# A change to a kernel

A Trainium2 kernel in raw Bass. Each change is traced through the code before it is run; then its result is given, and at the end why.

## The inputs

From the reference program:

~~~python
kernel_name = 'mk_seq_postln_d2_jaxref_r8_804cb2'
~~~

The reference program's inputs, by name, type and shape:

~~~text
L0_attn_x: float32 [2, 1024, 256]
L0_attn_w_qkv: float32 [256, 768]
L0_attn_w_out: float32 [256, 256]
L0_attn_b_out: float32 [256]
L0_ffn_W_up: float32 [1024, 256]
L0_ffn_W_gate: float32 [1024, 256]
L0_ffn_W_down: float32 [256, 1024]
L1_attn_Wq: float32 [256, 256]
L1_attn_Wkv: float32 [256, 128]
L1_attn_Wo: float32 [256, 256]
L1_attn_bo: float32 [256]
L1_ffn_w_gate: float32 [1024, 256]
L1_ffn_w_up: float32 [1024, 256]
L1_ffn_w_down: float32 [256, 1024]
~~~

## The kernel

This version passes the check below. Parts that the changes do not touch are left out, as marked.

~~~python
from contextlib import ExitStack
import numpy as np
import concourse.bass as bass
from concourse import mybir
ALU = mybir.AluOpType
ACT = mybir.ActivationFunctionType
AX = mybir.AxisListType
F32 = mybir.dt.float32
F32R = mybir.dt.float32r
BF16 = mybir.dt.bfloat16
P = 128
B, T, D = 2, 1024, 256
TOK = B * T
NT = TOK // P
TB = T // P
KD = D // P
H, HD = 16, 16
HG = 4
NG = H // HG
N = B * NG
E = 1024
KE = E // P
CH = 512
NC = TOK // CH
RING = 4
CT = CH // P
WIN, GLOB = 32, 64
PARTS = 3
Q_PART = (0, 0, 0, 1, 1, 2)
K_PART = (0, 1, 2, 0, 1, 0)
NPAIR = len(Q_PART)
BUFS = 3
NPOS = 9
# ... lines 34 to 39 left out
class Layer:
    def __init__(self, index):
        self.index = index
        self.first_row = 0 if index == 0 else NPOS
        self.score_rows = self.first_row + NPAIR * HD
        self.rows = self.score_rows + 2
        self.key_sets = HG if index == 0 else 3
        self.kv_width = D if index == 0 else D // HG
# ... lines 48 to 51 left out
def score_steps(qt):
    i0 = qt * P
    turn = max(GLOB, i0 + WIN)
    steps = [("left", a, b, 0) for a, b in cut(GLOB, turn)]
# ... lines 56 to 58 left out
    return sorted(steps, key=lambda s: s[1] // CH)
# ... lines 60 to 70 left out
def plan(layer, late, scores, values, ends):
    units = list(range(HG * TB)) if scores else []
# ... lines 73 to 76 left out
    steps, given = [], 0
# ... lines 78 to 98 left out
    if ends:
        steps += [(what, k, 0) for what, k in tail]
    return steps
def with_preparation(steps, nq):
    at = {2: [("gather", 0), ("turn_attn", 0), ("copy_attn", 0), ("gather", 1)],
          4: [("project", 0), ("add", 0), ("turn_attn", 1), ("copy_attn", 1)],
          6: [("project", 1), ("add", 1), ("normalise", 0)],
          8: [("turn_x", 0), ("high", 0), ("low", 0), ("normalise", 1)],
          10: [("turn_x", 1), ("high", 1), ("low", 1)]}
    out = []
    for step in steps:
        out.append(step)
# ... lines 111 to 117 stand in the diff
    x_loaded = [sem(f"x_loaded{c}") for c in range(NC)] if i == 0 else None
    ident_loaded = sem("ident_loaded") if i == 0 else None
    const_loaded = sem("const_loaded") if i == 0 else None
# ... lines 121 to 124 left out
    xt_dve = sem("xt_dve" + tag)
    proj_full = sem("proj_full" + tag)
    part1 = sem("part1_done" + tag)
# ... lines 128 to 134 stand in the diff
    cw_step = sem("cw_step" + tag)
    xc_ready = sem("xc_ready" + tag)
    ones_set = sem("ones_set" + tag)
    abs_sum = sem("abs_sum" + tag)
    total = sem("abs_total" + tag)
# ... lines 140 to 154 stand in the diff
            xct = sb(st, "xct", [P, KD, TOK], F32)
            xc = sb(st, "xc", [P, CT, D], F32)
            vt = sb(st, "vt", [P, B, T + GLOB], F32)
            cw = sb(st, "cw", [P, 4, NT], F32)
            units = [(b, m, c) for b in range(B) for m in (KD, 0, 1) for c in range(2)]
            v_units = list(range(B))
        turns = [(c, s, k) for c in range(NC) for s in range(1 + i) for k in range(KD)]
        def is_q(m):
            return m < KD
        def rows_of(m):
            return P if i == 0 or is_q(m) else L.kv_width
# ... lines 166 to 171 stand in the diff
            order = [("qk", u) for u in range(len(units))]
            order[4:4] = [("v", 0)]
            order += [("v", 1)]
# ... lines 175 to 186 stand in the diff
                cols = slice(c * CH, (c + 1) * CH)
                if i == 0 or is_q(m):
# ... lines 189 to 201 stand in the diff
                nc.gpsimd.memset(K.ones[:], 1.0).then_inc(ones_set, 1)
                nc.gpsimd.memset(K.power[:], -0.5).then_inc(ones_set, 1)
                pool.wait_ge(x_loaded[NC - 1], 16)
                for j, wt in enumerate(dram.ffn[0]):
                    wt = wt.rearrange("(k p) n -> p k n", p=P)
                    pool.dma_start(wf[:, j, :].rearrange("p (k n) -> p k n", k=wt.shape[1]), wt
                                   ).then_inc(ffn_loaded[j], 16)
                pool.dma_start(K.identb[:], dram.identb).then_inc(const_loaded, 16)
                pool.dma_start(K.tri[:], dram.tri).then_inc(const_loaded, 16)
                pool.dma_start(K.band[:], dram.band).then_inc(const_loaded, 16)
                for j in range(2):
                    pool.dma_start(K.bias[:, j, :], dram.bias[j].to_broadcast((P, D))).then_inc(const_loaded, 16)
                pool.wait_ge(const_loaded, 16 * 5)
        @block.scalar
        def _(act):
            if i == 0:
                act.dma_start(w[:], dram.wq[0].rearrange("(k p) n -> p k n", p=P)).then_inc(w_loaded, 16)
            else:
                act.dma_start(w[:, :, 0:D], dram.wq[1].rearrange("(k p) n -> p k n", p=P)).then_inc(w_loaded, 16)
                act.dma_start(w[:, :, D:NW], dram.wkv.rearrange("(k p) n -> p k n", p=P)).then_inc(w_loaded, 16)
                act.wait_ge(cw_step, 1)
                nc.scalar.activation(cw[:, 1, :], cw[:, 0, :], ACT.Exp, scale=-1.0).then_inc(cw_step, 1)
            for n, (c, s, k) in enumerate(turns):
                if k == 0:
                    act.wait_ge(xt_full, n + 1)
                    dst = xct if s else xt
                    nc.scalar.copy(dst[:, k, c * CH:(c + 1) * CH], ps[:, n % 2, :]).then_inc(xt_act, 1)
# ... lines 229 to 235 stand in the diff
                    if i == 0:
                        b, c = v_units[u]
                        for j in range(2):
                            nc.scalar.copy(K.v_all[:, b * NG:(b + 1) * NG, 2 * c + j, :],
                                           ps[:, 6 + u % 2, j * D:(j + 1) * D].rearrange("p (g d) -> p g d", g=NG)
                                           ).then_inc(v_done, 1)
                    else:
                        nc.scalar.copy(K.v_all[:, u * NG:(u + 1) * NG, :, :],
                                       ps[:, 6 + u, :].rearrange("p (t g d) -> p g t d", t=TB, g=NG)
                                       ).then_inc(v_done, 1)
                    continue
                b, m, c = units[u]
                r = rows_of(m)
# ... lines 249 to 255 stand in the diff
                    if c == 0:
                        nc.scalar.copy(vt[r:P, b, T:T + GLOB], ps[r:P, 2 + u % 4, 0:GLOB]).then_inc(vt_done, 1)
                if u >= 1:
                    second_part(u - 1)
            second_part(len(units) - 1)
        @block.vector
        def _(dve):
# ... lines 263 to 270 left out
            def scaled(c):
                if c >= 1:
                    dve.wait_ge(xt_full, turns.index((c - 1, 1, 1)) + 1)
                for t in range(CT):
                    nc.vector.tensor_scalar(xc[:, t, :], x[:, CT * c + t, :], cw[:, 3, CT * c + t:CT * c + t + 1],
                                            None, ALU.mult).then_inc(xc_ready, 1)
            for n, (c, s, k) in enumerate(turns):
                if i == 1 and s == 0 and k == 0:
                    scaled(c)
                if k == 1:
                    dve.wait_ge(xt_full, n + 1)
                    dst = xct if s else xt
                    nc.vector.tensor_copy(dst[:, k, c * CH:(c + 1) * CH], ps[:, n % 2, :]).then_inc(xt_dve, 1)
# ... lines 284 to 290 stand in the diff
                    j = piece
                    dve.wait_ge(ffn_loaded[j], 16)
                    nc.vector.tensor_reduce(wsum[:, j:j + 1], wf[:, j, :], AX.X, ALU.add,
                                            apply_absolute_value=True).then_inc(abs_sum, 1)
                elif piece == 3:
                    dve.wait_ge(total, 1)
                    nc.vector.tensor_scalar(K.scales[:], ps[:, 0, 0:3], 1.0 / (D * E), QUANT_EPS, ALU.mult,
                                            ALU.add).then_inc(tern, 1)
                    dve.wait_ge(tern, 1)
                    for s in range(2):
                        nc.vector.tensor_scalar(thr[:, s, :], K.scales[:], 0.5 - s, None, ALU.mult).then_inc(tern, 1)
# ... lines 302 to 311 stand in the diff
                        ternary(u - 1)
                    continue
                b, m, c = units[u]
                r = rows_of(m)
                dve.wait_ge(part1, u + 1)
                if u >= RING:
# ... lines 318 to 324 stand in the diff
        @block.tensor
        def _(pe):
# ... lines 327 to 342 left out
            for what, u in order:
                if what == "v":
# ... lines 345 to 358 left out
                    else:
                        pe.wait_ge(vt_done, 3 * (u + 1))
                        for t in range(TB):
                            j0 = GLOB + t * P
                            last = nc.tensor.transpose(ps[:, 6 + u, t * HG * HD:(t + 1) * HG * HD],
                                                       vt[L.kv_width:P, u, j0:j0 + P],
                                                       ident[L.kv_width:P, L.kv_width:P])
                    last.then_inc(v_full, 1)
                    continue
                b, m, c = units[u]
                if u >= 4:
                    pe.wait_ge(rest1, u - 3)
                    copies = sum((2 if cc == 0 else 1) for (_, mm, cc) in units[:u - 3] if mm == KD) if i else 0
                    if copies:
                        pe.wait_ge(vt_done, copies)
                src = xct if i == 1 and is_q(m) else xt
                t0 = b * T + c * CH
                for k in range(KD):
# ... lines 377 to 382 stand in the diff
    ps, attn, ident, identb, tri, band = K.ps, K.attn, K.ident, K.identb, K.tri, K.band
    R0, RS, RA = L.first_row, L.score_rows, L.rows
# ... lines 385 to 397 stand in the diff
    max_done = sem("max_done" + tag)
    m_high = sem("m_high" + tag)
# ... lines 400 to 408 left out
    evicted = sem("evicted" + tag)
    o_turned = sem("o_turned" + tag)
# ... lines 411 to 418 stand in the diff
        prob = sb(st, "prob" + tag, [P, 2, HG, CH], F32)
        wf = K.staging
        negm = sb(st, "negm" + tag, [P, NU], F32)
        mpart = sb(st, "mpart" + tag, [P, 2, P // 2], BF16)
        mrow = sb(st, "mrow" + tag, [P, P], BF16)
        ot = sb(st, "ot" + tag, [P, CH], F32)
        rec = sb(st, "rec" + tag, [P, 2, CT * HG], F32)
        first = plan(L, False, True, False, False)
        start = plan(L, False, True, True, False)
        steady = plan(L, True, True, True, False)
        final = with_preparation(plan(L, True, False, True, True), NQ)
        def all_groups(eng, step):
            step(0, 0, start)
            with eng.Fori(0, (N - 2) // BUFS) as turn_:
                for r in range(BUFS):
                    step(turn_ * BUFS + (r + 1), (r + 1) % BUFS, steady)
            step(N - 1, (N - 1) % BUFS, final)
# ... lines 436 to 451 stand in the diff
                sp.wait_ge(m_copied, n + 1)
                if i == 1 and n + 1 < N:
                    load_turn(n + 1)
# ... lines 455 to 484 stand in the diff
            def stage(n):
                buf = n % BUFS
                if i == 0:
                    nc.gpsimd.tensor_copy(vst[:, buf, :, :, 0:HD],
                                          K.v_all[:, n, :, :].rearrange("p t (h d) -> p t h d", h=HG)
                                          ).then_inc(v_staged, 1)
                else:
                    nc.gpsimd.tensor_copy(vst[:, buf, 0:TB, 0, 0:HD], K.v_all[:, n, :, :]).then_inc(v_staged, 1)
                    nc.gpsimd.tensor_copy(vst[0:GLOB, buf, TB, 0, 0:HD], K.v_all[0:GLOB, n, TB - 1, :]
                                          ).then_inc(v_staged, 1)
            for n in range(BUFS):
# ... lines 496 to 499 left out
            for n in range(N - BUFS):
                if i == 1 and n < 3:
# ... lines 502 to 504 left out
                    pool.dma_start(wf[:].rearrange("p (k n) -> p k n", k=wt.shape[1]), wt).then_inc(w_loaded, 16)
                    pool.wait_ge(w_loaded, 16 * (n + 1))
                    nc.gpsimd.tensor_copy(K.wffn[:, n, 0, :], wf[:]).then_inc(w_cut, 1)
                    pool.wait_ge(w_cut, 2 * n + 1)
                    nc.gpsimd.tensor_tensor(K.wffn[:, n, 1, :], wf[:], K.wffn[:, n, 0, :].bitcast(F32),
                                            ALU.subtract).then_inc(w_cut, 1)
# ... lines 511 to 514 left out
        def score_banks(u):
            return ps[:, S_BANK + 2 * (u % 2):S_BANK + 2 * (u % 2) + 2, :].rearrange("p a c -> p (a c)")
        @block.vector
        def _(dve):
            def step(group, buf, steps):
                for what, k, later in steps:
                    n = group + later
                    if what == "max":
                        lo, hi = maximum_columns(L, k % TB)
                        dve.wait_ge(s_full, n * NU + (k + 1))
                        nc.vector.tensor_reduce(negm[:, k:k + 1], score_banks(k)[:, lo:hi], AX.X, ALU.max,
# ... lines 526 to 531 stand in the diff
                                                ALU.subtract).then_inc(m_cut, 1)
                        dve.wait_ge(m_turned, n + 1)
                        if steps is not first:
                            dve.wait_ge(m_sent, n * 32)
                        nc.vector.tensor_copy(mrow[:], ps[:, SIDE, :].bitcast(BF16)[:, 0:P]).then_inc(m_copied, 1)
                    elif what == "norm":
# ... lines 538 to 540 left out
                        side = ps[:, SIDE, :].rearrange("p (a d) -> p a d", d=2 * HD)
                        nc.vector.reciprocal(rec[:, k, :], side[:, :, HD]).then_inc(o_rec, 1)
# ... lines 543 to 554 left out
        def _(act):
            def step(group, buf, steps):
                for what, k, later in steps:
                    n = group + later
                    if what == "exp":
                        half, kt = quads[k // HG]
                        lo, hi = columns_of(L, half, kt)
                        rows = key_tile(L, kt)[1]
                        q = k // HG
                        if k % HG == 0 and (q >= 2 or steps is not start):
                            act.wait_ge(values_done, n * NQ + (q - 1))
                        act.wait_ge(t_full, n * NX + (k + 1))
                        nc.scalar.activation(prob[0:rows, q % 2, k % HG, lo % CH:lo % CH + hi - lo],
                                             ps[0:rows, T_BANK + k % 2, lo % CH:lo % CH + hi - lo],
                                             ACT.Exp).then_inc(exp_done, 1)
                    elif what == "evict":
                        act.wait_ge(values_done, n * NQ + (last_quad[k] + 1))
                        if k == 1:
                            act.wait_ge(o_turned, n * 2 + 1)
# ... lines 574 to 580 stand in the diff
            def score(u, par):
                h, qt = u // TB, u % TB
                i0 = qt * P
                S = score_banks(u)
                q = qop[0:RS, par, h, i0:i0 + P]
                def mm(a, b, lhs, rhs, start):
                    return nc.tensor.matmul(S[:, a:b], lhs, rhs, start=start, stop=True, skip_group_check=True)
                if i == 0:
                    for a, b in cut(0, i0 + P):
                        mm(a, b, q, kop[0:RS, par, h, a:b], True)
# ... lines 591 to 602 left out
            def shifted(k, par):
# ... lines 604 to 606 left out
                j0, rows = key_tile(L, kt)
# ... lines 608 to 625 left out
            def values(qd, par):
# ... lines 627 to 631 left out
                if uniform:
                    for t in range(TB):
                        for h in range(HG):
                            nc.tensor.matmul(ps[32 * h:32 * h + 32, O_BANK, 0:GLOB], vst[:, par, t, 0, :],
                                             K.ones[:, 0:GLOB], start=(t == 0), stop=True, skip_group_check=True)
                for h in range(HG):
                    last = nc.tensor.matmul(ps[32 * h:32 * h + 32, O_BANK, lo % CH:lo % CH + hi - lo],
                                            vst[:, par, vt_, h % v_heads, :],
                                            prob[:, qd % 2, h, lo % CH:lo % CH + hi - lo],
                                            start=opening and not uniform, stop=True, skip_group_check=True)
                return last
            def step(group, buf, steps):
                for what, k, later in steps:
                    n = group + later
# ... lines 646 to 652 stand in the diff
                            pe.wait_ge(max_done, n * NU + (k - 1))
                        score(k, b).then_inc(s_full, 1)
                    elif what == "rows":
                        pe.wait_ge(m_cut, n + 1)
                        if steps is not first:
                            pe.wait_ge(normed, n * 2 - 1)
                        nc.tensor.transpose(ps[:, SIDE, :].bitcast(BF16)[:, 0:P],
                                            mpart[:].rearrange("p k u -> p (k u)"), identb[:]).then_inc(m_turned, 1)
                    elif what == "exp":
# ... lines 662 to 664 left out
                        if k >= 2 or steps is not start:
                            pe.wait_ge(exp_done, n * NX + (k - 1))
                        shifted(k, b).then_inc(t_full, 1)
                    elif what == "values":
# ... lines 669 to 673 left out
                        pe.wait_ge(exp_done, n * NX + HG * (k + 1))
                        values(k, b).then_inc(values_done, 1)
                    elif what == "norm":
                        pe.wait_ge(evicted, n * 2 + (k + 1))
                        if k == 1 and not (steps is final and later == 0):
                            pe.wait_ge(m_copied, n + 2)
                        elif k == 1 or steps is not start:
# ... lines 681 to 683 left out
                        for j in range(CT):
                            last = nc.tensor.transpose(ps[:, SIDE, j * P:(j + 1) * P], ot[:, j * P:(j + 1) * P],
                                                       ident[:])
# ... lines 687 to 694 stand in the diff
            for b in range(BUFS):
                used[b] = 1
            step(-1, -1, first)
            step(0, 0, start)
            with pe.Fori(0, (N - 2) // BUFS) as turn_:
                for r in range(BUFS):
                    used[(r + 2) % BUFS] = turn_ + (1 + (r + 2) // BUFS)
                    step(turn_ * BUFS + (r + 1), (r + 1) % BUFS, steady)
            step(N - 1, (N - 1) % BUFS, final)
class Preparation:
    STEPS = ("gather", "turn_attn", "copy_attn", "project", "add", "inverse", "normalise", "turn_x", "high", "low")
    def __init__(self, nc, sem, sb, stack, K, L):
        tag = str(L.index)
        self.nc, self.K = nc, K
        self.wo_loaded = sem("wo_loaded" + tag)
        self.residual = sem("residual" + tag)
        self.normed = sem("normed" + tag)
        self.gathered = sem("gathered" + tag)
        self.a_full = sem("a_full" + tag)
        self.a_done = sem("a_done" + tag)
        self.y_full = sem("y_full" + tag)
        self.n_full = sem("n_full" + tag)
        self.n_hi = sem("n_hi" + tag)
        self.n_lo = sem("n_lo" + tag)
        self.gate_full = sem("gate_full" + tag)
        self.added = [sem(f"added{tag}{s}") for s in range(2)]
        self.stat = [sem(f"stat{tag}{s}") for s in range(2)]
        self.mean_done = [sem(f"mean_done{tag}{s}") for s in range(2)]
        self.eps_done = [sem(f"eps_done{tag}{s}") for s in range(2)]
        self.rstd = [sem(f"rstd{tag}{s}") for s in range(2)]
        self.normal = [sem(f"normal{tag}{s}") for s in range(2)]
        self.stats = sb(stack, "stats" + tag, [P, 2, NT, 6], F32)
        self.mv = sb(stack, "mv" + tag, [P, 2, NT, 2], F32)
        self.inv = sb(stack, "inv" + tag, [P, 2, 2, NT], F32)
        self.wo = sb(stack, "wo" + tag, [P, KD, D], F32)
        self.ag = K.staging[:, 0:CT * D].rearrange("p (t d) -> p t d", t=CT)
        self.at = K.staging[:, CT * D:].rearrange("p (k c) -> p k c", k=KD)
        self.xs = sb(stack, "xs" + tag, [P, 2, 2, KD, CH], F32R)
    def bank(self, c, k):
        return self.K.ps[:, (0, 2, 6, 6)[c] + k, :]
    def dve(self, dve, what, c):
        nc, K = self.nc, self.K
        if what == "gather":
# ... lines 738 to 740 left out
            if c >= 1:
                dve.wait_ge(self.a_full, KD * c)
# ... lines 743 to 745 left out
        elif what == "copy_attn":
            if c >= 1:
                dve.wait_ge(self.y_full, 2 * c)
            for k in range(KD):
                dve.wait_ge(self.a_full, KD * c + k + 1)
                nc.vector.tensor_copy(self.at[:, k, :], self.bank(c, k)).then_inc(self.a_done, 1)
        elif what == "add":
            dve.wait_ge(self.residual, NT)
            for half in range(2):
                t0 = CT * c + 2 * half
# ... lines 756 to 762 stand in the diff
            for k in range(KD):
# ... lines 764 to 770 stand in the diff
            nc.vector.bn_stats(self.stats[:, second, t, :], x[:, t, :]).then_inc(self.stat[second], 1)
        for t in range(CT * c, CT * c + CT):
            dve.wait_ge(self.stat[second], t + 1)
            nc.vector.bn_aggr(self.mv[:, second, t, :], self.stats[:, second, t, :]).then_inc(self.mean_done[second], 1)
    def normalise(self, dve, c, second):
        nc, x = self.nc, self.K.x
        dve.wait_ge(self.rstd[second], c + 1)
        for t in range(CT * c, CT * c + CT):
            nc.vector.tensor_scalar(x[:, t, :], x[:, t, :], self.mv[:, second, t, 0:1],
                                    self.inv[:, second, 1, t:t + 1], ALU.subtract, ALU.mult
                                    ).then_inc(self.normal[second], 1)
    def inverse(self, pool, c, second):
        nc = self.nc
        tiles = slice(CT * c, CT * c + CT)
        pool.wait_ge(self.mean_done[second], CT * (c + 1))
        nc.gpsimd.tensor_scalar(self.inv[:, second, 0, tiles], self.mv[:, second, tiles, 1], LN_EPS, 0.0, ALU.add,
                                ALU.add).then_inc(self.eps_done[second], 1)
        pool.wait_ge(self.eps_done[second], c + 1)
        nc.gpsimd.tensor_tensor(self.inv[:, second, 1, tiles], self.inv[:, second, 0, tiles], self.K.power[:],
                                ALU.pow).then_inc(self.rstd[second], 1)
    def act(self, act, what, c):
        nc = self.nc
        if what == "high":
            if c >= 2:
                act.wait_ge(self.gate_full, KE * (c - 1))
            for k in range(KD):
                act.wait_ge(self.n_full, c * KD + k + 1)
                nc.scalar.copy(self.xs[:, c % 2, 0, k, :], self.bank(c, k)).then_inc(self.n_hi, 1)
    def pe(self, pe, what, c):
        nc, K = self.nc, self.K
        if what == "turn_attn":
            pe.wait_ge(self.gathered, c + 1)
            if c == 3:
                pe.wait_ge(self.n_lo, KD * c)
# ... lines 805 to 809 left out
        elif what == "project":
            if c == 0:
                pe.wait_ge(self.wo_loaded, 16)
            pe.wait_ge(self.a_done, KD * (c + 1))
# ... lines 814 to 827 left out
def feed_forward(nc, sem, sb, K, L, dram, prep):
    i = L.index
    tag = str(i)
    ps, x = K.ps, K.x
# ... lines 832 to 845 left out
    with ExitStack() as st:
# ... lines 847 to 855 left out
        if last_layer:
            @block.sync
            def _(sp):
                for c in range(NC):
                    sp.wait_ge(prep.normal[1], CT * (c + 1))
                    sp.dma_start(out_dst[:, CT * c:CT * c + CT, :], x[:, CT * c:CT * c + CT, :]).then_inc(stored, 16)
                sp.wait_ge(stored, 16 * NC)
        @block.gpsimd
        def _(pool):
            for u in range(NC * KE):
                c, e = u // KE, u % KE
                pool.wait_ge(h_hi, u + 1)
                nc.gpsimd.tensor_tensor(hs[:, e, 1, :], hf[:, u % 2, :], hs[:, e, 0, :].bitcast(F32),
                                        ALU.subtract).then_inc(h_lo, 1)
# ... lines 870 to 876 left out
        def _(act):
            def round_hidden(u):
# ... lines 879 to 882 left out
                nc.scalar.copy(hs[:, e, 0, :], hf[:, u % 2, :]).then_inc(h_hi, 1)
            for u in range(NC * KE):
# ... lines 885 to 891 left out
                for what, k in between.get(u, ()):
                    prep.act(act, what, k)
            round_hidden(NC * KE - 1)
        @block.vector
        def _(dve):
            def add_second(c):
                for half in range(2):
                    t0 = CT * c + 2 * half
                    dst = x[:, t0:t0 + 2, :].rearrange("p t d -> p (t d)")
                    dve.wait_ge(down_full, 2 * c + half + 1)
# ... lines 902 to 908 stand in the diff
                dve.wait_ge(silu_done, u + 1)
                if u >= 2:
                    dve.wait_ge(h_lo, u - 1)
                nc.vector.scalar_tensor_tensor(out=hf[:, u % 2, :], in0=ps[:, 2 * (u % 2) + 1, :],
                                               scalar=K.scales[:, 1:2] if i == 0 else 1.0, in1=sg[:, u % 2, :],
                                               op0=ALU.mult, op1=ALU.mult).then_inc(hid, 1)
                for what, k in between.get(u, ()):
                    prep.dve(dve, what, k)
# ... lines 917 to 923 left out
        def _(pe):
            def unit(u):
                c, e = u // KE, u % KE
                if e == 0 and c >= 2:
                    pe.wait_ge(prep.n_lo, KD * (c + 1))
# ... lines 929 to 942 left out
            def down(c):
                pe.wait_ge(h_lo, KE * (c + 1))
                for half in range(2):
                    if c >= 1:
                        pe.wait_ge(prep.added[1], 2 * (c - 1) + half + 1)
# ... lines 948 to 964 left out
def build(nc, dram):
    layers = (Layer(0), Layer(1))
    dram.q_parts = [nc.dram_tensor(f"q_parts{i}", (PARTS, N, HD, HG * T), BF16, kind="Internal").ap()
                    for i in range(2)]
    dram.k_parts = [nc.dram_tensor(f"k_parts{i}", (PARTS, N, HD, layers[i].key_sets * T), BF16, kind="Internal").ap()
                    for i in range(2)]
    with ExitStack() as top:
        def sb(stack, name, shape, dt):
            return stack.enter_context(nc.sbuf_tensor(name, shape, dt))
        def sem(name):
            return top.enter_context(nc.semaphore(name))
        K = Chip()
        K.ps = top.enter_context(nc.psum_tensor("ps", [P, 8, CH], F32))
        K.x = sb(top, "x", [P, NT, D], F32)
        K.ident = sb(top, "ident", [P, P], F32)
        K.identb = sb(top, "identb", [P, P], BF16)
        K.tri = sb(top, "tri", [P, 2, P], BF16)
        K.band = sb(top, "band", [P, P + 2 * WIN], BF16)
        K.ones = sb(top, "ones", [P, P], F32)
        K.power = sb(top, "power", [P, CT], F32)
        K.scales = sb(top, "scales", [P, 3], F32)
        K.bias = sb(top, "bias", [P, 2, D], F32)
        for L in layers:
            with ExitStack() as layer:
                K.wffn = sb(layer, f"ffn_parts{L.index}", [P, 3, 1 + L.index, KD * E], F32R)
                K.attn = sb(layer, f"attn{L.index}", [P, N, TB, HG * HD], F32)
                K.staging = sb(layer, f"staging{L.index}", [P, KD * E], F32)
# ... lines 992 to 998 stand in the diff
    u = np.ascontiguousarray(a, np.float32).view(np.uint32)
    return ((u + 0x7FFF + ((u >> 16) & 1)) >> 16).astype(np.uint16)
def three_parts(a):
    parts = []
    for _ in range(PARTS):
# ... lines 1004 to 1007 left out
def constants():
    r = np.arange(P)
    tri = np.where(r[None, :] > r[:, None], -1e30, 0.0)
    c = np.arange(P + 2 * WIN)
    band = np.where(np.abs(c[None, :] - WIN - r[:, None]) <= WIN, -1e9, 0.0)
    pos = np.arange(T)
    high, low, unit = (pos // P * P).astype(np.float32), (pos % P).astype(np.float32), np.ones(T, np.float32)
    left = np.stack([high] * 3 + [low] * 3 + [unit] * 3)
    mixed = np.where(((pos - GLOB) // GLOB) % 2 == 0, 1.0, -1.0).astype(np.float32)
    kpos = np.stack([left, -left, left * mixed], axis=1)
    slopes = np.float32(2.0 ** (-(2.0 ** -(np.log2(H) - 3.0)))) ** np.arange(1, H + 1, dtype=np.float32)
    s = three_parts(slopes)
    g = three_parts(-(slopes[:, None] * pos[None, :].astype(np.float32)))
    qpos = np.stack([np.broadcast_to(a[:, None], (H, T)) for a in (*s, *s)] + g).astype(np.float32)
    late = (pos % P >= P // 2).astype(np.float32)
    def by_group(a):
        a = a.reshape(NPOS, NG, HG, T).transpose(1, 0, 2, 3)
        return np.concatenate([a] * B)
    return {
        "ident": np.eye(P, dtype=np.float32), "identb": bf16_bits(np.eye(P)),
        "tri": bf16_bits(np.stack([tri, tri.T], axis=1)), "band": bf16_bits(band), "kpos": bf16_bits(kpos),
        "qpos": bf16_bits(by_group(qpos)), "qturn": bf16_bits(by_group(2.0 * qpos * late)),
    }
def kernel(**inputs):
# ... lines 1032 to 1053 left out
    dram = Dram()
    dram.x, dram.out = t["x"], out
    dram.ident, dram.identb, dram.tri, dram.band = t["ident"], t["identb"], t["tri"], t["band"]
    dram.kpos, dram.qpos, dram.qturn = t["kpos"], t["qpos"], t["qturn"]
    dram.wq, dram.wkv = (t["w_qkv0"], t["w_q1"]), t["w_kv1"]
    dram.wo, dram.bias = (t["w_out0"], t["w_out1"]), (t["b_out0"], t["b_out1"])
    dram.ffn = ((t["up0"], t["gate0"], t["down0"]), (t["gate1"], t["up1"], t["down1"]))
# ... lines 1061 to 1063 left out
~~~

## The check

Each version is built for the chip and then run in the instruction-level simulator with its race detector on. The run must end, and the outputs must be finite and agree with the reference within bounds. A version can fail by a data race, a semaphore race, a deadlock, NaN or inf, wrong values, a read of memory that it has not written, or a refusal by the build. The simulator fills memory that was never written with NaN and refuses most reads of bytes that still belong to an earlier tile.

## Change 1, to the kernel above

~~~diff
--- before.py
+++ after.py
@@ -111,7 +111,7 @@
         if step[0] == "values" and step[2] == 0:
             out += [(what, c, 0) for what, c in at.get(step[1], ())]
     return out
-def project(nc, sem, sb, K, L, dram):
+def project(nc, sem, sb, K, L, dram, prep):
     i = L.index
     tag = str(i)
     ps, x, ident = K.ps, K.x, K.ident
@@ -128,7 +128,8 @@
     rest1 = sem("rest1_done" + tag)
     part2 = sem("part2_done" + tag)
     part3 = sem("part3_done" + tag)
-    sent = [sem(f"parts_sent{tag}{k}") for k in range(RING)]
+    operands = K.operands
+    sent = operands.sent
     v_full = sem("v_full" + tag)
     v_done = sem("v_done" + tag)
     vt_done = sem("vt_done" + tag)
@@ -140,15 +141,16 @@
     tern = sem("ternary_step" + tag)
     NW = 3 * D if i == 0 else D + 2 * L.kv_width
     with ExitStack() as st:
-        xt = sb(st, "xt" + tag, [P, KD, TOK], F32)
+        xt = K.attn[:].rearrange("p n t d -> p (n t d)").rearrange("p (k t) -> p k t", k=KD)
         w = sb(st, "wqkv" + tag, [P, KD, NW], F32)
-        part = sb(st, "part" + tag, [P, RING, PARTS, CH], BF16)
-        rest = sb(st, "rest" + tag, [P, RING, CH], F32)
+        part = [buf[:, BUFS - 1, :, :].rearrange("p h t -> p (h t)")[:, j * PARTS * CH:(j + 1) * PARTS * CH]
+                .rearrange("p (k c) -> p k c", k=PARTS) for buf in (K.qop, K.kop) for j in range(RING // 2)]
+        rest = K.staging[:].rearrange("p (r c) -> p r c", r=RING)
         if i == 0:
             wf = sb(st, "wffn", [P, 3, KD * E], F32)
             wsum = sb(st, "wsum", [P, 3], F32)
             thr = sb(st, "thr", [P, 2, 3], F32)
-            below = K.staging
+            below = prep.xs[:].rearrange("p r s k c -> p (r s k c)")[:, 0:KD * E]
             units = [(b, m, c) for b in range(B) for m in range(2 * KD) for c in range(2)]
             v_units = [(b, c) for b in range(B) for c in range(TB // 2)]
         else:
@@ -166,6 +168,8 @@
         def sent_before(u, k):
             return sum(1 if i == 0 or is_q(m) else L.key_sets
                        for w_, (_, m, _) in enumerate(units[:u]) if w_ % RING == k)
+        K.parts_in_dram = [16 * sent_before(len(units), k) for k in range(RING)]
+        half_way = len(units) // 2
         if i == 0:
             order = [o for u in range(0, len(units), 2) for o in (("qk", u), ("qk", u + 1), ("v", u // 2))]
         else:
@@ -175,12 +179,21 @@
         block = st.enter_context(nc.Block())
         @block.sync
         def _(sp):
-            if i == 0:
+            if i == 1:
+                operands.constants(sp, 0)
+                operands.constants(sp, 1)
+            else:
                 xv = dram.x.rearrange("(t p) d -> p t d", p=P)
                 sp.dma_start(ident[:], dram.ident).then_inc(ident_loaded, 16)
                 for c in range(NC):
                     sp.dma_start(x[:, CT * c:CT * c + CT, :], xv[:, CT * c:CT * c + CT, :]).then_inc(x_loaded[c], 16)
+                operands.constants(sp, 0)
+                operands.constants(sp, 1)
             for u, (b, m, c) in enumerate(units):
+                if u == half_way + 2:
+                    for k in range(RING):
+                        sp.wait_ge(sent[k], 16 * sent_before(half_way, k))
+                    operands.load(sp, 0)
                 sp.wait_ge(part3, u + 1)
                 sp.wait_ge(part2, u + 1)
                 r = rows_of(m)
@@ -189,13 +202,12 @@
                     g0 = b * NG + (m % KD) * (NG // KD)
                     dst = (dram.q_parts if is_q(m) else dram.k_parts)[i][:, g0:g0 + NG // KD]
                     dst = dst.rearrange("k g d (h t) -> (g d h) k t", t=T)[:, :, cols]
-                    sp.dma_start(dst, part[0:r, u % RING, :, :]).then_inc(sent[u % RING], 16)
+                    sp.dma_start(dst, part[u % RING][0:r, :, :]).then_inc(sent[u % RING], 16)
                 else:
                     dst = dram.k_parts[i][:, b * NG:(b + 1) * NG].rearrange("k g d (s t) -> s (g d) k t", t=T)
                     for s in range(L.key_sets):
-                        sp.dma_start(dst[s, :, :, cols], part[0:r, u % RING, :, :]).then_inc(sent[u % RING], 16)
-            for k in range(RING):
-                sp.wait_ge(sent[k], 16 * sent_before(len(units), k))
+                        sp.dma_start(dst[s, :, :, cols], part[u % RING][0:r, :, :]).then_inc(sent[u % RING], 16)
+            operands.load(sp, 1)
         if i == 0:
             @block.gpsimd
             def _(pool):
@@ -229,7 +241,7 @@
             def second_part(u):
                 r = rows_of(units[u][1])
                 act.wait_ge(rest1, u + 1)
-                nc.scalar.copy(part[0:r, u % RING, 1, :], rest[0:r, u % RING, :]).then_inc(part2, 1)
+                nc.scalar.copy(part[u % RING][0:r, 1, :], rest[0:r, u % RING, :]).then_inc(part2, 1)
             for what, u in order:
                 if what == "v":
                     act.wait_ge(v_full, u + 1)
@@ -249,7 +261,7 @@
                 act.wait_ge(proj_full, u + 1)
                 if u >= RING:
                     act.wait_ge(sent[u % RING], 16 * sent_before(u, u % RING))
-                nc.scalar.activation(part[0:r, u % RING, 0, :], ps[0:r, 2 + u % 4, :], ACT.Copy,
+                nc.scalar.activation(part[u % RING][0:r, 0, :], ps[0:r, 2 + u % 4, :], ACT.Copy,
                                      scale=0.25 if is_q(m) else 1.0).then_inc(part1, 1)
                 if i == 1 and not is_q(m):
                     nc.scalar.copy(vt[r:P, b, c * CH:(c + 1) * CH], ps[r:P, 2 + u % 4, :]).then_inc(vt_done, 1)
@@ -284,7 +296,7 @@
             def third_part(u):
                 r = rows_of(units[u][1])
                 dve.wait_ge(part2, u + 1)
-                nc.vector.tensor_tensor(part[0:r, u % RING, 2, :], rest[0:r, u % RING, :], part[0:r, u % RING, 1, :],
+                nc.vector.tensor_tensor(part[u % RING][0:r, 2, :], rest[0:r, u % RING, :], part[u % RING][0:r, 1, :],
                                         ALU.subtract).then_inc(part3, 1)
             def ternary(piece):
                 if piece < 3:
@@ -302,10 +314,10 @@
                 else:
                     j = piece - 4
                     dve.wait_ge(tern, 3 + 2 * j)
-                    nc.vector.tensor_scalar(below[:], wf[:, j, :], thr[:, 1, j:j + 1], None, ALU.is_lt).then_inc(tern, 1)
+                    nc.vector.tensor_scalar(below, wf[:, j, :], thr[:, 1, j:j + 1], None, ALU.is_lt).then_inc(tern, 1)
                     dve.wait_ge(tern, 4 + 2 * j)
                     nc.vector.scalar_tensor_tensor(out=K.wffn[:, j, 0, :], in0=wf[:, j, :], scalar=thr[:, 0, j:j + 1],
-                                                   in1=below[:], op0=ALU.is_gt, op1=ALU.subtract).then_inc(tern, 1)
+                                                   in1=below.bitcast(F32), op0=ALU.is_gt, op1=ALU.subtract).then_inc(tern, 1)
             for what, u in order:
                 if what == "v":
                     if i == 0 and u >= 1:
@@ -318,7 +330,7 @@
                     dve.wait_ge(part3, u - RING + 1)
                 nc.vector.scalar_tensor_tensor(
                     out=rest[0:r, u % RING, :], in0=ps[0:r, 2 + u % 4, :], scalar=0.25 if is_q(m) else 1.0,
-                    in1=part[0:r, u % RING, 0, :], op0=ALU.mult, op1=ALU.subtract).then_inc(rest1, 1)
+                    in1=part[u % RING][0:r, 0, :], op0=ALU.mult, op1=ALU.subtract).then_inc(rest1, 1)
                 if u >= 1:
                     third_part(u - 1)
             third_part(len(units) - 1)
@@ -377,6 +389,31 @@
                     last = nc.tensor.matmul(ps[:, 2 + u % 4, :], w[:, k, m * P:(m + 1) * P],
                                             src[:, k, t0:t0 + CH], start=(k == 0), stop=(k == KD - 1))
                 last.then_inc(proj_full, 1)
+class Operands:
+    def __init__(self, nc, sem, K, L, dram):
+        tag = str(L.index)
+        self.K, self.L, self.dram = K, L, dram
+        self.loaded = [sem(f"operands_loaded{tag}{k}") for k in range(BUFS)]
+        self.const_rows = [sem(f"constant_rows{tag}{k}") for k in range(2)]
+        self.sent = [sem(f"parts_sent{tag}{k}") for k in range(RING)]
+        self.loads = 2 * NPAIR + L.index
+        self.consts = 1 + L.index
+    def constants(self, sp, buf):
+        L, kop, kpos = self.L, self.K.kop, self.dram.kpos
+        sp.dma_start(kop[L.score_rows:L.rows, buf, :, :],
+                     kpos[NPOS - 2:NPOS, 0:1, :].to_broadcast((2, L.key_sets, T))).then_inc(self.const_rows[buf // (BUFS - 1)], 16)
+        if L.index == 1:
+            sp.dma_start(kop[0:NPOS, buf, :, :], kpos).then_inc(self.const_rows[buf // (BUFS - 1)], 16)
+    def load(self, sp, n):
+        L, qop, kop, buf = self.L, self.K.qop, self.K.kop, n % BUFS
+        for r in range(NPAIR):
+            rows = slice(L.first_row + HD * r, L.first_row + HD * (r + 1))
+            sp.dma_start(qop[rows, buf, :, :].rearrange("p h t -> p (h t)"),
+                         self.dram.q_parts[L.index][Q_PART[r], n]).then_inc(self.loaded[buf], 16)
+            sp.dma_start(kop[rows, buf, :, :].rearrange("p h t -> p (h t)"),
+                         self.dram.k_parts[L.index][K_PART[r], n]).then_inc(self.loaded[buf], 16)
+        if L.index == 1:
+            sp.dma_start(qop[0:NPOS, buf, :, :], self.dram.qpos[n]).then_inc(self.loaded[buf], 16)
 def attend(nc, sem, sb, K, L, dram, prep):
     i = L.index
     tag = str(i)
@@ -385,13 +422,12 @@
     quads = quads_of(L)
     NU, NX, NQ = HG * TB, HG * len(quads), len(quads)
     last_quad = [max(q for q in range(NQ) if quads[q][0] == half) for half in range(2)]
-    group_loads = 2 * NPAIR + i
+    operands, qop, kop = K.operands, K.qop, K.kop
+    loaded = operands.loaded
     S_BANK, T_BANK, O_BANK, SIDE = 0, 4, 6, 7
-    loaded = [sem(f"operands_loaded{tag}{k}") for k in range(BUFS)]
     turn_loaded = sem("turning_operand_loaded") if i == 1 else None
     fills = sem("constants_filled" + tag)
     FILLS = 2 + 2 * i
-    const_rows = sem("constant_rows" + tag)
     v_staged = sem("v_staged" + tag)
     residual = prep.residual
     s_full = sem("s_full" + tag)
@@ -411,8 +447,6 @@
     o_rec = sem("o_rec" + tag)
     normed = prep.normed
     with ExitStack() as st:
-        qop = sb(st, "qop" + tag, [P, BUFS, HG, T], BF16)
-        kop = sb(st, "kop" + tag, [P, BUFS, L.key_sets, T], BF16)
         turn = sb(st, "qturn", [P, HG, T], BF16) if i == 1 else None
         v_heads = HG if i == 0 else 1
         vst = sb(st, "vst" + tag, [P, BUFS, TB + i, v_heads, 2 * HD], F32)
@@ -436,16 +470,6 @@
         block = st.enter_context(nc.Block())
         @block.sync
         def _(sp):
-            def load(n):
-                buf = n % BUFS
-                for r in range(NPAIR):
-                    rows = slice(R0 + HD * r, R0 + HD * (r + 1))
-                    sp.dma_start(qop[rows, buf, :, :].rearrange("p h t -> p (h t)"),
-                                 dram.q_parts[i][Q_PART[r], n]).then_inc(loaded[buf], 16)
-                    sp.dma_start(kop[rows, buf, :, :].rearrange("p h t -> p (h t)"),
-                                 dram.k_parts[i][K_PART[r], n]).then_inc(loaded[buf], 16)
-                if i == 1:
-                    sp.dma_start(qop[0:NPOS, buf, :, :], dram.qpos[n]).then_inc(loaded[buf], 16)
             def load_turn(n):
                 sp.dma_start(turn[0:NPOS, :, :], dram.qturn[n]).then_inc(turn_loaded, 16)
             def send_rows(n):
@@ -455,30 +479,28 @@
                 for k in range(2):
                     sp.dma_start(qop[RS + k:RS + k + 1, n % BUFS, :, :].rearrange("o h t -> o (h t)"),
                                  mrow[k * P // 2:k * P // 2 + NU, :]).then_inc(m_sent, 16)
-            for buf in range(BUFS):
-                for v in range(L.key_sets):
-                    sp.dma_start(kop[RS:RA, buf, v, :], dram.kpos[NPOS - 2:NPOS, 0, :]).then_inc(const_rows, 16)
-                    if i == 1:
-                        sp.dma_start(kop[0:NPOS, buf, v, :], dram.kpos[:, v, :]).then_inc(const_rows, 16)
-            sp.wait_ge(fills, FILLS)
-            load(0)
             if i == 1:
+                sp.wait_ge(fills, 1)
                 load_turn(0)
+            for k in range(RING):
+                sp.wait_ge(operands.sent[k], K.parts_in_dram[k])
+            operands.constants(sp, BUFS - 1)
+            operands.load(sp, BUFS - 1)
             sp.dma_start(prep.wo[:], dram.wo[i].rearrange("(k p) n -> p k n", p=P)).then_inc(prep.wo_loaded, 16)
-            load(1)
             send_rows(0)
-            load(2)
             for n in range(N - 1):
                 if 1 <= n <= N - BUFS:
                     sp.wait_ge(values_done, n * NQ)
-                    load(n - 1 + BUFS)
+                    operands.load(sp, n - 1 + BUFS)
                 send_rows(n + 1)
         @block.gpsimd
         def _(pool):
-            nc.gpsimd.memset(vst[:], 1.0).then_inc(fills, 1)
-            nc.gpsimd.memset(mpart[:], 0.0).then_inc(fills, 1)
             if i == 1:
                 nc.gpsimd.memset(turn[:], 0.0).then_inc(fills, 1)
+                pool.wait_ge(fills, 1)
+            nc.gpsimd.memset(mpart[:], 0.0).then_inc(fills, 1)
+            nc.gpsimd.memset(vst[:], 1.0).then_inc(fills, 1)
+            if i == 1:
                 pool.wait_ge(fills, 3)
                 nc.gpsimd.memset(vst[GLOB:P, :, TB, :, :], 0.0).then_inc(fills, 1)
             pool.wait_ge(fills, FILLS)
@@ -526,6 +548,8 @@
                                                 negate=True).then_inc(max_done, 1)
                     elif what == "rows":
                         dve.wait_ge(max_done, n * NU + NU)
+                        if steps is first:
+                            dve.wait_ge(fills, FILLS)
                         nc.vector.tensor_copy(mpart[:, 0, 0:NU], negm[:]).then_inc(m_high, 1)
                         dve.wait_ge(m_high, n + 1)
                         nc.vector.tensor_tensor(mpart[:, 1, 0:NU], negm[:], mpart[:, 0, 0:NU],
@@ -574,7 +598,6 @@
                         nc.scalar.copy(ot[:], ps[:, O_BANK, :]).then_inc(evicted, 1)
                     elif what in Preparation.STEPS:
                         prep.act(act, what, k)
-            act.wait_ge(fills, FILLS)
             all_groups(act, step)
         @block.tensor
         def _(pe):
@@ -646,7 +669,11 @@
                     b = (buf + later) % BUFS
                     if what == "max":
                         if k == 0:
-                            pe.wait_ge(loaded[b], times_used(n, b) * (16 * group_loads))
+                            if steps is first:
+                                pe.wait_ge(operands.const_rows[0], 16 * operands.consts * (BUFS - 1))
+                            elif steps is steady:
+                                pe.wait_ge(operands.const_rows[1], 16 * operands.consts)
+                            pe.wait_ge(loaded[b], times_used(n, b) * (16 * operands.loads))
                             if i == 1:
                                 pe.wait_ge(turn_loaded, n * 16 + 16)
                         if steps is not first or k >= 2:
@@ -687,8 +714,6 @@
                         last.then_inc(o_turned, 1)
                     elif what in Preparation.STEPS:
                         prep.pe(pe, what, k)
-            pe.wait_ge(fills, FILLS)
-            pe.wait_ge(const_rows, 16 * BUFS * L.key_sets * (1 + i))
             used = [0] * BUFS
             def times_used(n, b):
                 return used[b]
@@ -756,7 +781,7 @@
                 dst = K.x[:, t0:t0 + 2, :].rearrange("p t d -> p (t d)")
                 dve.wait_ge(self.y_full, 2 * c + half + 1)
                 nc.vector.tensor_tensor(dst, self.bank(c, half), dst, ALU.add).then_inc(self.added[0], 1)
-            self.measure(dve, c, 0)
+            self.mean_and_variance(dve, c, 0)
         elif what == "normalise":
             self.normalise(dve, c, 0)
         elif what == "low":
@@ -764,7 +789,7 @@
                 dve.wait_ge(self.n_hi, c * KD + k + 1)
                 nc.vector.tensor_tensor(self.xs[:, c % 2, 1, k, :], self.bank(c, k),
                                         self.xs[:, c % 2, 0, k, :].bitcast(F32), ALU.subtract).then_inc(self.n_lo, 1)
-    def measure(self, dve, c, second):
+    def mean_and_variance(self, dve, c, second):
         nc, x = self.nc, self.K.x
         for t in range(CT * c, CT * c + CT):
             dve.wait_ge(self.added[second], t // 2 + 1)
@@ -902,7 +927,7 @@
                     nc.vector.scalar_tensor_tensor(out=dst, in0=ps[:, 4 + half, :],
                                                    scalar=K.scales[:, 2:3] if i == 0 else 1.0, in1=dst,
                                                    op0=ALU.mult, op1=ALU.add).then_inc(prep.added[1], 1)
-                prep.measure(dve, c, 1)
+                prep.mean_and_variance(dve, c, 1)
             for u in range(NC * KE):
                 c, e = u // KE, u % KE
                 dve.wait_ge(gate_full, u + 1)
@@ -992,7 +1017,10 @@
                 prep = Preparation(nc, sem, sb, layer, K, L)
                 with ExitStack() as values:
                     K.v_all = sb(values, f"v_all{L.index}", [P, N, TB, L.kv_width // NG], F32)
-                    project(nc, sem, sb, K, L, dram)
+                    K.qop = sb(values, f"qop{L.index}", [P, BUFS, HG, T], BF16)
+                    K.kop = sb(values, f"kop{L.index}", [P, BUFS, L.key_sets, T], BF16)
+                    K.operands = Operands(nc, sem, K, L, dram)
+                    project(nc, sem, sb, K, L, dram, prep)
                     attend(nc, sem, sb, K, L, dram, prep)
                 feed_forward(nc, sem, sb, K, L, dram, prep)
 def bf16_bits(a):
~~~

### Trace

1. The hunks, in order.
 - `project` gains `prep`.
 - `sent` comes from `K.operands`.
 - `xt` becomes a view of `K.attn`, `part` a list of four views in slot 2 of `K.qop`/`K.kop`, `rest` a view of `K.staging`, and `below` a view of `prep.xs`.
 - `K.parts_in_dram` and `half_way` are added.
 - SP in `project` issues `constants` for slots 0 and 1, `load(0)` mid-loop and `load(1)` at the end. Its closing wait on `sent` goes.
 - ACT and DVE index `part` differently, and `below` is read through a bitcast.
 - Class `Operands` is added (`loaded`, `const_rows` ×2, `sent`).
 - `attend` loses its own `qop`, `kop` and loads. SP waits `sent` there and fills slot 2.
 - Pool fills are reordered. The `fills` waits of ACT and PE go, and DVE gains one.
 - PE waits `const_rows` at the "max" step.
 - `measure` is renamed. `build` allocates `qop`/`kop` beside `v_all`.

2. Shapes of the views. `attn` holds 8·8·64 = 4096 floats per partition, and `xt` needs 2·2048 = 4096. `staging` holds 2048, and `rest` needs 4·512 = 2048. `xs` holds 2·2·2·512 = 4096, and `below` takes 2048. A slot of `qop` is 4·1024 = 4096 bf16, and two parts take 2·3·512 = 3072. In layer 1 a slot of `kop` is 3·1024 = 3072, exactly full. Nothing runs past an end.

3. Space in layer 0 `project`, in bytes: top about 20636, `wffn` 24576, `attn` 16384, `staging` 8192, preparation 19712, `v_all` 16384, `qop`+`kop` 49152, `w` 6144, `wf` 24576, about 185.8 KB in all. Layer 1: 20636+49152+16384+8192+19712+4096+24576+18432, then `w` 3072, `xct` 16384, `xc` 4096, `vt` 8704, `cw` 256, about 193.7 KB. The limit, by the Trainium skill's SBUF page, is about 208 KiB = 212992. Both fit. `attend` held its operands before as well.

4. Is `below` legal as F32R? DVE writes 0 or 1 there and reads it as `below.bitcast(F32)`. The file already uses that form on `hs` and `xs`. The write is ordered before the read by `dve.wait_ge(tern, 4 + 2 * j)`, and the next overwrite by `3 + 2 * j`. Preparation first touches `xs` in the final step of `attend`, a later block. The move also keeps `below` off `staging`, where `rest` now lives. Closed.

5. Does `load(0)` read DRAM parts not yet landed? Layer 0 has 16 units, `half_way` = 8, and units 0..7 are batch 0. At u = 10 SP waits `sent[k] >= 32` for each k. Could unit 8's increments on `sent[0]` stand in for unit 4's? The skill's DMA page warns of exactly that for two DMAs in flight on one semaphore. ACT writes unit 8's part only after `act.wait_ge(sent[u % RING], 16 * sent_before(u, u % RING))`, that is 32, and SP issues unit 8 only after `part3` reaches 9. So unit 4 has landed before unit 8 is issued. Units 10 and 11 come later on SP itself, so `sent[2]` and `sent[3]` are unambiguous.

6. Layer 1: 12 units, half 6, loading at u = 8. Units 0 and 1 are keys with three sends each. `sent_before(6, ·)` gives 4, 4, 1, 1, so the waits are 64, 64, 16, 16. Units 6 and 7 (three sends each, slots 2 and 3) were issued only after ACT saw 16 there. The counts agree. `load(1)` reads group 1, also batch 0, covered by the same waits, while remaining sends write groups 4..7.

7. Do the early loads hit live parts? `load(0)`, `load(1)` and their constants write slots 0 and 1. `part` lives in `buf[:, BUFS - 1, :, :]`, slot 2. They are disjoint.

8. Slot 2 in `attend`: sends may still be reading `part` when the project block ends. The buffers live in the `values` stack, so nothing is reallocated over them. SP runs `sp.wait_ge(operands.sent[k], K.parts_in_dram[k])`, the full total, before `constants(sp, BUFS - 1)` and `load(BUFS - 1)`. `send_rows(2)` is also behind it. Loads of batch 1 groups come later on the same sequencer and are covered by the same totals. ACT and DVE uses of slot 2 precede the sends through `part2` and `part3`.

9. Constant rows. Layer 0 issues one DMA per slot and layer 1 two, so `consts` = 1 + i. `const_rows[buf // (BUFS - 1)]` maps slots 0, 1 to index 0 and slot 2 to index 1. PE in `first` waits 16·consts·2: 32 or 64, the sum of all increments. `start` scores group 1, slot 1, covered by that. The first steady step scores group 2, slot 2, and waits `const_rows[1]` at 16·consts. Later trips repeat a met wait. The contents: `kpos[7:9, 0:1, :]` broadcast over the key sets is the unit rows that the removed loop copied per set, and the shapes (2, key_sets, T) match; `kpos` (9, 3, T) matches `kop[0:NPOS]` in layer 1.

10. `loaded` counts: each `load` makes 12 + i DMAs, and `loads` = 12 + i. PE multiplies the use count by 16·loads. Layer 1's `qop[0:NPOS]` is among them, so no row below `score_rows` stays unwritten.

11. The removed `fills` waits. `vst`: Pool waits FILLS before staging, but PE's `v_staged` wait would stand in left-out lines, as it had to for staged data before. `mpart`: DVE waits FILLS in `rows` of `first` before its first copy, and PE transposes after `m_cut`. `turn`: the memset is the only increment before `pool.wait_ge(fills, 1)`; SP waits 1, then loads, and PE waits `turn_loaded`. Layer 1 totals: turn 1, mpart and vst 3, tail 4 = FILLS; layer 0: 2. ACT itself touches none of the filled buffers in its printed steps.

12. Could SP stall for ever? In `attend` it waits `fills` 1 (Pool needs nothing for it), then sends already issued, then `send_rows(0)` on scores of group 0, whose loads and constants were issued in `project`. Moving `load(2)` ahead of `send_rows(0)` adds no dependency on PE. In `project` the mid-loop wait concerns sends issued at u ≤ 7. No cycle.

13. Aliases across phases: `attn` and `staging` are used by `attend` and preparation only after the project block has ended, and the printed engines' last reads are inside that block. Layer 1 constants land over layer 0 memory, but after layer 0's last block, as the existing `w` load on ACT does. The rename of `measure` reaches both printed callers. Semaphores grow by one per layer; the total cannot be formed from the printed lines.

14. Weighing: no fault was found. The riskiest new access is the slot-2 refill over `part` bytes still being sent, closed by the `K.parts_in_dram` waits; next is the mid-project `load(0)`, closed by the `sent_before(half_way, k)` waits. Some doubt remains for left-out lines and the broadcast form. The forecast is that the version passes.

Verdict before the run: it passes the check (chance of passing: 86 in 100).

### Result

The version passed the check.

## Why change 1 passed

A near version failed with a data race:

~~~text
RaceCondition: Single-core race (core 0)
WRITE(mpart0) without proper synchronization with prior op WRITE(mpart0) which is Pool instruction #15, but this WRITE is only synchronized with Pool instructions through #14.
Prior Instruction I-630 :  PL Memset out=[dt.bfloat16@mpart0_set:[[128, 128], [1, 128]]] mode=Const constant=0  update:S[constants_filled0]++1
Current Instruction I-738 : DVE TensorCopy wait:S[max_done0]>=32 out=[dt.bfloat16@mpart0_set:[[128, 128], [1, 32]]] in=[dt.float32@negm0_set:[[32, 128], [1, 32]]]  update:S[m_high0]++1
~~~

From that version to this one:

~~~diff
--- before.py
+++ after.py
@@ -549,4 +549,6 @@
                     elif what == "rows":
                         dve.wait_ge(max_done, n * NU + NU)
+                        if steps is first:
+                            dve.wait_ge(fills, FILLS)
                         nc.vector.tensor_copy(mpart[:, 0, 0:NU], negm[:]).then_inc(m_high, 1)
                         dve.wait_ge(m_high, n + 1)
@@ -680,6 +682,4 @@
                     elif what == "rows":
                         pe.wait_ge(m_cut, n + 1)
-                        if steps is first:
-                            pe.wait_ge(fills, FILLS)
                         if steps is not first:
                             pe.wait_ge(normed, n * 2 - 1)
~~~

The easiest break is the zero fill of `mpart`. Before the change, `pe.wait_ge(fills, FILLS)` held PE before its first score. DVE inherited that order through `s_full` and `max_done`, so its first copy came after Pool's memset. The change removes that wait and SP's `sp.wait_ge(fills, FILLS)` before `load(0)`, so scores no longer depend on the `mpart` fill.

The near version put a PE wait inside its "rows" step, after `pe.wait_ge(m_cut, n + 1)`. That is too late, because DVE had already written. The message names the pair: Pool memset I-630 writes `mpart0`, and DVE copy I-738 writes it with only `wait:S[max_done0]>=32`, ordered with Pool through #14 but not #15.

This version has `dve.wait_ge(fills, FILLS)` before that copy. In layer 0 FILLS is 2, the `mpart` and `vst` memsets. In layer 1 it is 4. PE's transpose follows `m_cut`, so it also sees the zeros in columns 32 to 63 of each half, which DVE never writes.

The rule comes from the message: two engines' writes to the same bytes need a wait between them. For these two writes, inside one block, the Bass code supplies it only through a semaphore. A memset landing after the copy would zero the maxima; that outcome is not run.

On a chip. No chip run of this version is shown, and a pass in the simulator leaves that open.

The trace in hindsight. Step 11 decided it: it names DVE's FILLS wait before the first copy and PE's order through `m_cut`. Step 14 ranked the slot-2 refill and the mid-project load as riskier; the near run failed at `mpart`. 

The counts recompute: 185792 bytes in layer 0 with `wsum` and `thr`, 193692 in layer 1; waits 64, 64, 16, 16; `const_rows` 32 or 64. Step 11's `v_staged` wait and step 9's groups per plan rest on left-out lines. For this simulated version, the pass settles step 14's doubt about the broadcast form and the left-out lines.

To carry over. When a start-up wait on one engine is removed or moved, list every other engine that was ordered behind it through a chain of semaphores, and check that each first write over a filled buffer still has a wait before it.
